# A change to a kernel

A Trainium2 kernel in raw Bass. Each change is traced through the code before it is run; then its result is given, and at the end why.

## The inputs

From the reference program:

~~~python
kernel_name = 'mk_macaron_d1_jaxref_r4_b288b8'
_drawn_inputs = setup_inputs
def setup_inputs(seed: int=0):
    np.random.seed(seed)
    _w = jnp.asarray
    def _L0_attn_setup():
        import jax, jax.numpy as jnp
        import numpy as np
        HIDDEN = 256
        HEADS = 16
        HEAD_DIM = HIDDEN // HEADS
        ROPE_BASE = 10000.0
        def _rope_cos_sin(seq_len, dim):
            inv_freq = 1.0 / ROPE_BASE ** (jnp.arange(0, dim, 2, dtype=jnp.float32) / dim)
            t = jnp.arange(seq_len, dtype=jnp.float32)
            freqs = jnp.einsum('i,j->ij', t, inv_freq)
            emb = jnp.concatenate([freqs, freqs], axis=-1)
            return (jnp.cos(emb), jnp.sin(emb))
        def _apply_rope(x, cos, sin):
            x1, x2 = (x[..., 0::2], x[..., 1::2])
            c = cos[..., :x1.shape[-1]]
            s = sin[..., :x1.shape[-1]]
            return jnp.concatenate([x1 * c - x2 * s, x1 * s + x2 * c], axis=-1)
        key = jax.random.key(seed)
        ks = jax.random.split(key, 9)
        B, S = (4, 512)
        lim = 1.0 / np.sqrt(HIDDEN)
        def lin(kw, kb):
            W = jax.random.uniform(kw, (HIDDEN, HIDDEN), jnp.float32, -lim, lim)
            b = jax.random.uniform(kb, (HIDDEN,), jnp.float32, -lim, lim)
            return (W, b)
        Wq, bq = lin(ks[0], ks[1])
        Wk, bk = lin(ks[2], ks[3])
        Wv, bv = lin(ks[4], ks[5])
        Wo, bo = lin(ks[6], ks[7])
        x = jax.random.normal(ks[8], (B, S, HIDDEN), jnp.float32)
        return {'x': x, 'Wq': Wq, 'bq': bq, 'Wk': Wk, 'bk': bk, 'Wv': Wv, 'bv': bv, 'Wo': Wo, 'bo': bo}
    _L0_attn_in = _L0_attn_setup()
    def _L0_ffn_setup():
        import jax, jax.numpy as jnp
        import numpy as np
        B, T, D, E, TOP_K = (4, 1024, 256, 8, 2)
        CAPACITY_FACTOR = 1.5
        key = jax.random.key(seed)
        k1, k2, k3 = jax.random.split(key, 3)
        x = jax.random.normal(k1, (B, T, D), dtype=jnp.float32)
        Wr = jax.random.normal(k2, (E, D), dtype=jnp.float32) * 0.02
        We = jax.random.normal(k3, (E, D, D), dtype=jnp.float32) * 0.02
        return {'x': x, 'Wr': Wr, 'We': We}
    _L0_ffn_in = _L0_ffn_setup()
    _d = {'L0_attn_x': _L0_attn_in['x'], 'L0_attn_Wq': _L0_attn_in['Wq'], 'L0_attn_bq': _L0_attn_in['bq'], 'L0_attn_Wk': _L0_attn_in['Wk'], 'L0_attn_bk': _L0_attn_in['bk'], 'L0_attn_Wv': _L0_attn_in['Wv'], 'L0_attn_bv': _L0_attn_in['bv'], 'L0_attn_Wo': _L0_attn_in['Wo'], 'L0_attn_bo': _L0_attn_in['bo'], 'L0_ffn_Wr': _L0_ffn_in['Wr'], 'L0_ffn_We': _L0_ffn_in['We']}
    _x0 = _d['L0_attn_x']
    _d['L0_attn_x'] = jax.random.normal(jax.random.fold_in(jax.random.key(seed), 1), (2, 4096, 256), dtype=_x0.dtype)
    del _x0
    return _d
def setup_inputs(seed=0):
    import zlib
    import numpy as np
    out = dict(_drawn_inputs(seed))
    spreads = {}
    factors = {'L0_attn_Wq': 8.0,
     'L0_attn_bq': 8.0,
     'L0_attn_Wk': 8.0,
     'L0_attn_bk': 8.0,
     'L0_attn_Wv': 6.153,
     'L0_attn_bv': 4.923,
     'L0_attn_bo': 3.107}
    for name, (base, spread) in spreads.items():
        noise = np.random.default_rng([zlib.crc32(name.encode()), seed]).standard_normal(out[name].shape)
        drawn = base * np.exp(spread * noise) if base else spread * noise
        out[name] = jnp.asarray(drawn.astype(out[name].dtype))
    for name, factor in factors.items():
        out[name] = (out[name] * factor).astype(out[name].dtype)
    return out
~~~

## The kernel

This version passes the check below. Parts that the changes do not touch are left out, as marked.

~~~python
import concourse.bass as bass
import numpy as np
from concourse import mybir
# ... lines 4 to 9 stand in the diff
P = 128
B, S, D = 2, 4096, 256
H, HD = 16, 16
E, TOPK = 8, 2
CAP = int(S * TOPK / E * 1.5) + 1
EPS = 1e-5
NC = D // P
NT = B * S // P
TG = 4
GT = TG * P
NG = NT // TG
GB = NG // B
SCALE = HD ** -0.5
DMA = 16
def hold(eng, sem, value, tick):
    eng.wait_ge(sem, value)
    eng.sem_inc(tick, 1)
class Chain:
    def __init__(self, eng, sem, per_round, rounds_done):
        self.eng, self.sem, self.per_round, self.n = eng, sem, per_round, 0
        self.base = rounds_done * per_round if rounds_done is not None else 0
    def add(self, ins):
        self.n += 1
        ins.then_inc(self.sem, 1)
    def settle(self):
        self.eng.wait_ge(self.sem, self.base + self.n)
    def step(self, ins):
        self.add(ins)
        self.settle()
# ... lines 39 to 42 left out
def norm_buffers(nc, ctx, name, ident, xnT, wr=None, logits=None):
    def sb(n, shape, dt=F32):
        return [ctx.enter_context(nc.sbuf_tensor(f"{name}_{n}{u}", shape, dt)) for u in range(2)]
    def sem(n):
        return nc.alloc_semaphore(f"{name}_{n}")
    nm = NormBuffers()
    nm.ident, nm.xnT, nm.wr, nm.logits = ident, xnT, wr, logits
    nm.xn, nm.xt = sb("xn", [P, TG, D]), sb("xt", [P, NC, GT])
    nm.stats, nm.mv = sb("stats", [P, TG, 6]), sb("mv", [P, TG, 2])
    nm.var, nm.root_, nm.r0, nm.r1, nm.rs = (sb(n, [P, TG]) for n in ("var", "root", "r0", "r1", "rs"))
    nm.pT = [ctx.enter_context(nc.psum_tensor(f"{name}_pT{c}", [P, GT], F32)) for c in range(NC)]
    if wr is not None:
        nm.pL = ctx.enter_context(nc.psum_tensor(f"{name}_pL", [P, TG * E], F32))
    nm.s_st = [sem(f"st{u}") for u in range(2)]
    nm.s_a = sem("stats")
    nm.s_b = sem("newton")
    nm.s_var = sem("var")
    nm.s_root = sem("root")
    nm.s_xn = sem("xn")
    nm.s_tr = sem("tr")
    nm.s_xt = sem("xt")
    nm.s_lg = sem("lg")
    nm.s_lc = sem("lc")
    nm.s_tick = sem("tick")
# ... lines 67 to 79 left out
        last = ve.bn_stats(nm.stats[u][:, i, :], x[:, i, :])
# ... lines 81 to 83 left out
        last = ve.bn_aggr(nm.mv[u][:, i, :], nm.stats[u][:, i, :])
# ... lines 85 to 102 left out
        last = ve.tensor_scalar(nm.xn[u][:, i, :], x[:, i, :], nm.mv[u][:, i, 0:1],
                                rs[:, i:i + 1], ALU.subtract, ALU.mult)
# ... lines 105 to 119 left out
        last = ac.activation(nm.xt[u][:, c, :], nm.pT[c][:, :], ACT.Copy)
# ... lines 121 to 142 left out
def norm_phase(nc, name, x, xnT, ident_in, Wr, logits):
    U = 4
    with ExitStack() as ctx:
        def sb(n, shape, dt=F32):
            return ctx.enter_context(nc.sbuf_tensor(f"{name}_{n}", shape, dt))
        def sem(n):
            return nc.alloc_semaphore(f"{name}_{n}")
# ... lines 150 to 153 left out
        nm = norm_buffers(nc, ctx, name + "_n", ident, xnT, wr, logits)
        with nc.Block() as block:
            @block.sync
            def _(sp):
                sp.dma_start(ident[:, :], ident_in).then_inc(s_c, DMA)
                sp.dma_start(wr[:, :, :], Wr).then_inc(s_c, DMA)
                def load(g, u):
                    sp.dma_start(xg[u][:, :, :], x[bass.ds(g, 1), :, :, :].rearrange("g p i d -> p (g i) d"))\
                      .then_inc(s_x[u], DMA)
# ... lines 163 to 217 left out
def route_phase(nc, name, logits, weight, consts, We, we, s_we):
    before_in, order_in = consts
    with ExitStack() as ctx:
        def sb(n, shape, dt=F32):
            return ctx.enter_context(nc.sbuf_tensor(f"{name}_{n}", shape, dt))
        N = NT * E
        before32 = sb("before32", [P, P])
        before = sb("before", [P, P], BF16)
# ... lines 226 to 239 left out
        s_c, s_ch, s_g, s_e, s_ma, s_mm = (nc.alloc_semaphore(f"{name}_{n}")
# ... lines 241 to 303 left out
def expert_phase(nc, name, x, xnT, we, s_we, weight, out, then=None):
    EP = 2
    NP = E // EP
    PAIRS = TG * NP
    STEPS = TG * E
    with ExitStack() as ctx:
        def sb(n, shape, dt=F32):
            return ctx.enter_context(nc.sbuf_tensor(f"{name}_{n}", shape, dt))
        def sem(n):
            return nc.alloc_semaphore(f"{name}_{n}")
# ... lines 314 to 317 left out
        ps = [ctx.enter_context(nc.psum_tensor(f"{name}_ps{k}", [P, EP * D], F32)) for k in range(NP)]
# ... lines 319 to 321 left out
        s_st = [sem(f"st{u}") for u in range(2)]
        s_mm = sem("mm")
        s_ac = sem("acc")
        s_tick = sem("tick")
        nm = None
# ... lines 327 to 336 left out
        with nc.Block() as block:
            @block.sync
            def _(sp):
                def load(g, u):
                    hold(sp, s_ac, g * STEPS + STEPS, s_tick)
                    sp.dma_start(xt[u][:, :, :], xnT[bass.ds(g, 1), :, :, :].rearrange("g p c t -> p (g c) t"))\
                      .then_inc(s_xt[u], DMA)
                    sp.dma_start(xg[u][:, :, :], x[bass.ds(g, 1), :, :, :].rearrange("g p i d -> p (g i) d"))\
                      .then_inc(s_x[u], DMA)
# ... lines 346 to 368 left out
            def _(pe):
# ... lines 370 to 372 left out
                def body(g, u, it, first):
                    pe.wait_ge(s_xt[u], it * DMA + DMA)
                    for i in range(TG):
                        for k in range(NP):
                            pe.wait_ge(s_ac, g * STEPS + (2 * STEPS + (i - 1) * E + (k + 1) * EP))
# ... lines 378 to 388 left out
            def _(ve):
                ve.sem_inc(s_ac, 2 * STEPS)
                for u in range(2):
                    ve.sem_inc(s_st[u], DMA)
                if nm:
                    norm_begin_vector(nm, ve)
                def body(g, u, it, first):
                    ve.wait_ge(s_x[u], it * DMA + DMA)
                    ve.wait_ge(s_st[u], it * DMA + DMA)
                    if nm:
                        ve.wait_ge(nm.s_xn, g + 1)
                    for i in range(TG):
                        for e in range(E):
                            n = i * E + e
                            if e % EP == 0:
                                ve.wait_ge(s_mm, g * PAIRS + (i * NP + e // EP + 1))
                            if e:
                                ve.wait_ge(s_ac, g * STEPS + (2 * STEPS + n))
                            src = xg if e == 0 else (acb, acc)[(e - 1) % 2]
                            dst = (acb, acc)[e % 2]
                            ve.scalar_tensor_tensor(
                                out=dst[u][:, i, :], in0=ps[e // EP][:, (e % EP) * D:(e % EP + 1) * D],
                                scalar=weight[:, bass.ds(g * TG + i, 1), e],
                                in1=src[u][:, i, :], op0=ALU.mult, op1=ALU.add).then_inc(s_ac, 1)
# ... lines 413 to 426 left out
                    groups(ac, body, lambda: norm_turned(nm, ac, NG - 1, NG // 2 - 1, 1))
def qkv_phase(nc, name, xnT, wts, biases, tables, parts, v_out):
    wqk_in, wv_in = wts
# ... lines 430 to 436 stand in the diff
        def sem(n):
            return nc.alloc_semaphore(f"{name}_{n}")
        wqk, wv = sb("wqk", [P, NC, 4, P]), sb("wv", [P, NC, D])
        bqk, bv, bs = sb("bqk", [P, 4]), sb("bv", [P, D]), sb("bs", [P, 4])
        xt = [sb(f"xt{r}", [P, NC, GT]) for r in range(R)]
        cs = [sb(f"cs{r}", [P, 2, GT]) for r in range(R)]
# ... lines 443 to 450 stand in the diff
        s_c = sem("const")
        s_bs = sem("bs")
        s_xt = [sem(f"xt{r}") for r in range(R)]
        s_cs = [sem(f"cs{r}") for r in range(R)]
        s_st = [sem(f"st{u}") for u in range(2)]
        s_sv = [sem(f"sv{u}") for u in range(2)]
        s_qk = sem("qk")
        s_v = sem("v")
        s_ev = sem("evac")
        s_vc = sem("vcopy")
        s_mu = sem("mult")
# ... lines 462 to 469 stand in the diff
            with eng.Fori(0, NG // R - 1) as it:
                for r in range(R):
# ... lines 472 to 474 left out
        def table(r):
            return [cs[r][:, k:k + 1, :].to_broadcast([P, 2, GT]) for k in range(2)]
        with nc.Block() as block:
            @block.sync
            def _(sp):
                for dst, src in ((wqk[:, :, :, :], wqk_in), (wv[:, :, :], wv_in), (bqk[:, :], bqk_in),
                                 (bv[:, :], bv_in)):
                    sp.dma_start(dst, src).then_inc(s_c, DMA)
                def load(g, r):
                    sp.dma_start(xt[r][:, :, :], xnT[bass.ds(g, 1), :, :, :].rearrange("g p c t -> p (g c) t"))\
                      .then_inc(s_xt[r], DMA)
                    for k, tab in enumerate((cos_in, sin_in)):
                        sp.dma_start(cs[r][:, k:k + 1, :], tab[:, bass.ds(g, 1), :]).then_inc(s_cs[r], DMA)
                for r in range(R):
                    load(r, r)
                def body(g, r, it, last):
                    u = r % 2
                    hold(sp, s_vc, g + 3, s_tick)
                    sp.dma_start(v_out[:, :, bass.ds(g, 1), :].rearrange("p h g n -> p h (g n)"),
                                 vt[u][:, :, :, :].rearrange("p h i d -> p h (i d)")).then_inc(s_sv[u], DMA)
                    hold(sp, s_lo, g + 2, s_tick)
                    for n in range(N_PARTS):
                        for half in range(2):
# ... lines 498 to 504 stand in the diff
                for u in range(2):
                    sp.wait_ge(s_st[u], DMA * (4 * N_PARTS * NG // 2 + 1))
# ... lines 507 to 527 left out
            def _(ac):
                ac.sem_inc(s_ev, 1)
                ac.wait_ge(s_c, 4 * DMA)
                ac.activation(bs[:, 0:2], bqk[:, 0:2], ACT.Copy, scale=SCALE)
                ac.activation(bs[:, 2:4], bqk[:, 2:4], ACT.Copy).then_inc(s_bs, 1)
                ac.wait_ge(s_bs, 1)
                def evacuate(g):
                    ac.wait_ge(s_qk, g + 1)
                    ac.wait_ge(s_r, g + 1)
                    for m in range(4):
                        dst = (ev, od)[m % 2]
                        act = ac.activation(dst[:, m // 2, :], pqk[m][:, :], ACT.Identity,
# ... lines 540 to 542 left out
                def body(g, r, it, last):
                    u = r % 2
                    ac.wait_ge(s_st[u], it * (4 * N_PARTS * DMA * R // 2) + (4 * N_PARTS * DMA * (r // 2) + DMA))
                    ac.wait_ge(s_r, g + 2)
# ... lines 547 to 558 stand in the diff
                    ve.sem_inc(s_st[u], DMA)
                    ve.sem_inc(s_sv[u], DMA)
                ve.wait_ge(s_c, 4 * DMA)
                def products(g, r, it):
# ... lines 563 to 565 left out
                    ve.wait_ge(s_r, g + 1)
                    ve.tensor_tensor(ec[:, :, :], ev[:, :, :], cos, ALU.mult)
# ... lines 568 to 574 stand in the diff
                def values(g, r, it):
                    u = r % 2
                    ve.wait_ge(s_v, g + 1)
                    ve.wait_ge(s_sv[u], it * (DMA * R // 2) + (DMA * (r // 2) + DMA))
                    for i in range(TG):
                        add = ve.tensor_tensor(
                            vt[u][:, :, i, :],
                            pv[2 * u + i // 2][:, (i % 2) * D:(i % 2 + 1) * D].rearrange("p (h d) -> p h d", d=HD),
                            bv[:, :].rearrange("p (h d) -> p h d", d=HD), ALU.add)
                    add.then_inc(s_vc, 1)
                products(0, 0, 0)
                rotate(0)
# ... lines 587 to 600 stand in the diff
                        values(*after)
                rounds(ve, body)
            @block.gpsimd
            def _(gp):
                def body(g, r, it, last):
                    cos, sin = table(r)
                    gp.wait_ge(s_cs[r], it * (2 * DMA) + 2 * DMA)
                    gp.wait_ge(s_ev, g + 2)
                    gp.wait_ge(s_r, g + 1)
                    gp.tensor_tensor(es[:, :, :], ev[:, :, :], sin, ALU.mult)
# ... lines 611 to 663 stand in the diff
        s_pv = sem("pv")
# ... lines 665 to 894 stand in the diff
    with ExitStack() as ctx:
        def sb(n, shape, dt=F32):
            return ctx.enter_context(nc.sbuf_tensor(f"{name}_{n}", shape, dt))
        def sem(n):
            return nc.alloc_semaphore(f"{name}_{n}")
        ident, wr = sb("ident", [P, P]), sb("wr", [P, NC, E])
        spread = sb("spread", [H, P])
        wo = sb("wo", [P, NC, D])
        bo_sb = sb("bo", [P, D])
        at = [sb(f"at{u}", [P, NC, GT]) for u in range(2)]
# ... lines 905 to 912 left out
        py = [ctx.enter_context(nc.psum_tensor(f"{name}_py{k}", [P, 2 * D], F32)) for k in range(4)]
# ... lines 914 to 920 left out
        s_st = [sem(f"st{u}") for u in range(2)]
# ... lines 922 to 926 left out
        s_tick = sem("tick")
        nm = norm_buffers(nc, ctx, name + "_n", ident, xnT, wr, logits)
        rows = att[0:HD, :, :, :].rearrange("d h b s -> (d h) b s").rearrange("(c p) b s -> p c b s", p=P)
        sums = att[HD:HD + 1, :, :, :].rearrange("o h b s -> (o h) b s")
        with nc.Block() as block:
            @block.sync
            def _(sp):
                sp.dma_start(alls[:, :], sums.rearrange("h b s -> (h b s)").rearrange("(p n) -> p n", p=P))\
                  .then_inc(s_sum, DMA)
                for dst, src in ((ident[:, :], ident_in), (wr[:, :, :], Wr), (spread[:, :], spread_in),
                                 (wo[:, :, :], Wo), (bo_sb[:, :], bo)):
                    sp.dma_start(dst, src).then_inc(s_c, DMA)
                def load(g, u):
                    tokens = bass.ds(g * GT, GT)
                    for c in range(NC):
                        sp.dma_start(at[u][:, c, :], rows[:, c, :, :].rearrange("p b s -> p (b s)")[:, tokens])\
                          .then_inc(s_at[u], DMA)
                    sp.dma_start(xg[u][:, :, :], x[bass.ds(g, 1), :, :, :].rearrange("g p i d -> p (g i) d"))\
                      .then_inc(s_x[u], DMA)
# ... lines 946 to 1020 left out
            def _(gp):
                gp.wait_ge(s_c, 5 * DMA)
                with gp.Fori(0, NG // 2) as it:
                    for u in range(2):
                        gp.wait_ge(s_x[u], it * DMA + DMA)
                        gp.wait_ge(s_o, it * 2 + (u + 1))
# ... lines 1027 to 1030 left out
            def _(ve):
                ve.sem_inc(s_an, 1)
                ve.sem_inc(s_o, 2)
                for u in range(2):
                    ve.sem_inc(s_st[u], DMA)
# ... lines 1036 to 1045 left out
                def body(g, u, it, nth):
# ... lines 1047 to 1050 left out
                    ve.wait_ge(s_st[u], it * DMA + DMA)
# ... lines 1052 to 1068 left out
def program(nc, x, w, c, out):
    def grouped(ap):
        return ap.rearrange("(g i p) d -> g p i d", i=TG, p=P)
    def dram(n, shape, dt=F32):
        return nc.dram_tensor(n, shape, dt, kind="Internal").ap()
# ... lines 1074 to 1084 stand in the diff
        def ffn(name, x, xnT, out, then=None):
            with nc.sbuf_tensor(f"{name}_we", [P, NC, E, D], F32) as we:
                s_we = nc.alloc_semaphore(f"{name}_we")
                route_phase(nc, name + "r", logits, weight, (c["before"], c["order"]), w["We"], we, s_we)
                expert_phase(nc, name + "e", x, xnT, we, s_we, weight, out, then)
        norm_phase(nc, "f1n", grouped(x), xnT[0], c["ident"], w["Wr"], logits)
# ... lines 1091 to 1097 stand in the diff
def shape_constants():
    inv_freq = (np.float32(1.0) / np.float32(10000.0) ** (np.arange(0, HD, 2, dtype=np.float32) / np.float32(HD)))
    angle = np.arange(S, dtype=np.float32)[:, None] * inv_freq.astype(np.float32)[None, :]
    rows = np.repeat(np.arange(HD // 2), H)
    def table(f):
        t = f(angle).astype(np.float32)[:, rows].T.reshape(P, GB, GT)
        return np.ascontiguousarray(np.concatenate([t] * B, axis=1))
# ... lines 1105 to 1112 left out
def kernel(L0_attn_x, L0_attn_Wq, L0_attn_bq, L0_attn_Wk, L0_attn_bk, L0_attn_Wv, L0_attn_bv,
# ... lines 1114 to 1120 left out
    X = {n: np.asarray(a) for n, a in dict(
# ... lines 1122 to 1144 left out
~~~

## The check

Each version is built for the chip and then run in the instruction-level simulator with its race detector on. The run must end, and the outputs must be finite and agree with the reference within bounds. A version can fail by a data race, a semaphore race, a deadlock, NaN or inf, wrong values, a read of memory that it has not written, or a refusal by the build. The simulator fills memory that was never written with NaN and refuses most reads of bytes that still belong to an earlier tile.

## Change 1, to the kernel above

~~~diff
--- before.py
+++ after.py
@@ -4,6 +4,7 @@
 from contextlib import ExitStack
 F32 = mybir.dt.float32
 BF16 = mybir.dt.bfloat16
+F32R = mybir.dt.float32r
 ALU = mybir.AluOpType
 ACT = mybir.ActivationFunctionType
 AX = mybir.AxisListType
@@ -430,7 +431,7 @@
     bqk_in, bv_in = biases
     cos_in, sin_in = tables
     R = 4
-    N_PARTS = 3
+    N_PARTS = 2
     with ExitStack() as ctx:
         def sb(n, shape, dt=F32):
             return ctx.enter_context(nc.sbuf_tensor(f"{name}_{n}", shape, dt))
@@ -443,8 +444,7 @@
         ev, od = sb("even", [P, 2, GT]), sb("odd", [P, 2, GT])
         ec, es, oc, os_ = (sb(n, [P, 2, GT]) for n in ("ec", "es", "oc", "os"))
         rot = sb("rot", [P, 2, 2, GT])
-        rest = sb("rest", [P, 2, 2, GT])
-        pt = [[sb(f"part{n}{u}", [P, 2, 2, GT], BF16) for n in range(N_PARTS)] for u in range(2)]
+        pt = [[sb(f"part{n}{u}", [P, 2, 2, GT], F32R) for n in range(N_PARTS)] for u in range(2)]
         vt = [sb(f"v{u}", [P, H, TG, HD]) for u in range(2)]
         pqk = [ctx.enter_context(nc.psum_tensor(f"{name}_pqk{k}", [P, GT], F32)) for k in range(4)]
         pv = [ctx.enter_context(nc.psum_tensor(f"{name}_pv{k}", [P, 2 * D], F32)) for k in range(4)]
@@ -462,8 +462,6 @@
         s_po = sem("pool")
         s_r = sem("rot")
         s_hi = sem("hi")
-        s_r1 = sem("rest")
-        s_mi = sem("mid")
         s_lo = sem("lo")
         s_tick = sem("tick")
         def rounds(eng, body):
@@ -498,7 +496,7 @@
                             for w in range(2):
                                 sp.dma_start(
                                     parts[w][n, half, :, bass.ds(g, 1), :].rearrange("p g t -> p (g t)"),
-                                    pt[u][n][:, half, w, :]).then_inc(s_st[u], DMA)
+                                    pt[u][n][:, half, w, :].bitcast(F32)).then_inc(s_st[u], DMA)
                     if not isinstance(g, int):
                         load(g + R, r)
                 rounds(sp, body)
@@ -547,12 +545,10 @@
                     ac.activation(pt[u][0][:, :, :, :], rot[:, :, :, :], ACT.Copy).then_inc(s_hi, 1)
                     if not last:
                         evacuate(g + 1)
-                    ac.wait_ge(s_r1, g + 2)
-                    ac.activation(pt[u][1][:, :, :, :], rest[:, :, :, :], ACT.Copy).then_inc(s_mi, 1)
                 rounds(ac, body)
             @block.vector
             def _(ve):
-                for s in (s_r, s_r1, s_lo):
+                for s in (s_r, s_lo):
                     ve.sem_inc(s, 1)
                 ve.sem_inc(s_vc, 2)
                 for u in range(2):
@@ -568,7 +564,7 @@
                     ve.tensor_tensor(os_[:, :, :], od[:, :, :], sin, ALU.mult).then_inc(s_mu, 1)
                 def rotate(g):
                     ve.wait_ge(s_mu, g + 1)
-                    ve.wait_ge(s_r1, g + 1)
+                    ve.wait_ge(s_lo, g + 1)
                     ve.tensor_tensor(rot[:, 0, :, :], ec[:, :, :], os_[:, :, :], ALU.subtract)
                     ve.wait_ge(s_po, g + 1)
                     ve.tensor_tensor(rot[:, 1, :, :], es[:, :, :], oc[:, :, :], ALU.add).then_inc(s_r, 1)
@@ -587,14 +583,10 @@
                 values(0, 0, 0)
                 def body(g, r, it, last):
                     u, after = r % 2, (g + 1, (r + 1) % R, it + (r + 1) // R)
-                    ve.wait_ge(s_hi, g + 1)
-                    ve.wait_ge(s_lo, g + 1)
-                    ve.tensor_tensor(rest[:, :, :, :], rot[:, :, :, :], pt[u][0][:, :, :, :],
-                                     ALU.subtract).then_inc(s_r1, 1)
                     if not last:
                         products(*after)
-                    ve.wait_ge(s_mi, g + 1)
-                    ve.tensor_tensor(pt[u][2][:, :, :, :], rest[:, :, :, :], pt[u][1][:, :, :, :],
+                    ve.wait_ge(s_hi, g + 1)
+                    ve.tensor_tensor(pt[u][1][:, :, :, :], rot[:, :, :, :], pt[u][0][:, :, :, :].bitcast(F32),
                                      ALU.subtract).then_inc(s_lo, 1)
                     if not last:
                         rotate(g + 1)
@@ -611,53 +603,57 @@
                     gp.tensor_tensor(oc[:, :, :], od[:, :, :], cos, ALU.mult).then_inc(s_po, 1)
                 rounds(gp, body)
 def attend_phase(nc, name, parts, v_in, out, rows_dram):
-    q_parts, k_parts = parts
-    NH = B * H
+    NPAIR = B * H // 2
+    PB = NPAIR // B
     QB = 512
-    QUAD = 4
-    QU = QUAD * QB
+    NQ = 2
+    QU = NQ * QB
     SB = S // QU
     KT = S // P
-    TQ = QU // P
-    KC = 2
-    TERMS = [(0, 0), (0, 1), (0, 2), (1, 0), (1, 1), (2, 0)]
+    TI = QU // P
+    CW = 2 * QB
+    CQ = S // CW
+    TQ = 2 * TI
+    TERMS = [(0, 0), (1, 0), (0, 1)]
     ROWS = HD * len(TERMS)
+    HALF = P // 2
     NB = 2
     NS = 3
     NX = 4
+    LAG = 2
+    QUAD = 2 * NQ
     TILES = KT * QUAD
-    COPY_AT = QUAD
-    SLOTS = TILES + 1
-    AHEAD = TILES // 4
-    PAIRS = TQ * S // (QB * KC)
+    COPY_AT = QUAD + 2
+    EVENTS = TILES + 1
+    E0 = 8
+    STEPS = TI * CQ
+    AHEAD = 8
+    RED = 2 * STEPS
     W = 32
-    CH = 6
+    CH = 3
     BL = 32
-    assert SLOTS % NS == 0 and KT % NX == 0 and PAIRS * KC == TILES and SB == 2
-    assert AHEAD % (S // QB) == 0 and AHEAD // KC > CH
+    assert EVENTS % NS == 0 and KT % NX == 0 and STEPS == KT and SB == 4 and PB == 8
     with ExitStack() as ctx:
         def sb(n, shape, dt=F32):
             return ctx.enter_context(nc.sbuf_tensor(f"{name}_{n}", shape, dt))
         def sem(n):
             return nc.alloc_semaphore(f"{name}_{n}")
-        Q = [sb(f"q{p}", [P, S], BF16) for p in range(NB)]
-        K = [sb(f"k{p}", [P, S], BF16) for p in range(NB)]
-        vst = [sb(f"vst{p}", [P, KT, HD]) for p in range(NB)]
-        V = [sb(f"v{p}", [P, KT, W]) for p in range(NB)]
-        Vl = sb("vlast", [P, W])
+        Q = [sb(f"q{p}", [P, S], F32R) for p in range(NB)]
+        K = [sb(f"k{p}", [P, S], F32R) for p in range(NB)]
+        vst = [sb(f"vst{p}", [P, 2, KT, HD]) for p in range(NB)]
+        V = [sb(f"v{p}", [P, 2, KT, W]) for p in range(NB)]
         Ex = [sb(f"ex{j}", [P, QB]) for j in range(NX * QUAD)]
         O = sb("o", [P, QB])
-        mx = sb("mx", [P, TQ, PAIRS // TQ])
-        nm, rest, rest2 = sb("nm", [P, TQ]), sb("rest", [P, TQ]), sb("rest2", [P, TQ])
-        m3 = sb("m3", [P, 2 * BL], BF16)
-        m3T = sb("m3T", [P, 2 * BL], BF16)
+        mx = sb("mx", [P, TQ, CQ])
+        nm = sb("nm", [P, TQ])
+        m2 = sb("m2", [P, 2 * TQ], F32R)
+        m2T = sb("m2T", [P, 2 * TQ])
         ps = [ctx.enter_context(nc.psum_tensor(f"{name}_s{k}", [P, QB], F32)) for k in range(NS)]
-        pm = [ctx.enter_context(nc.psum_tensor(f"{name}_m{k}", [P, KC * QB], F32)) for k in range(2)]
+        pm = [ctx.enter_context(nc.psum_tensor(f"{name}_m{k}", [P, CW], F32)) for k in range(2)]
         po = ctx.enter_context(nc.psum_tensor(f"{name}_po", [P, QB], F32))
         s_ld = [sem(f"load{p}") for p in range(NB)]
         s_lv = [sem(f"loadv{p}") for p in range(NB)]
         s_vh = sem("vh")
-        s_vl = sem("vl")
         s_one = sem("ones")
         s_s = sem("scores")
         s_e = sem("exp")
@@ -665,230 +661,231 @@
         s_m = sem("mtile")
         s_mr = sem("mred")
         s_ch = sem("chain")
-        s_m3 = sem("m3")
+        s_m2 = sem("m2")
         s_row = sem("rowout")
         s_mq = sem("mq")
         s_out = sem("out")
         s_tick = sem("tick")
-        LOADS = 2 * len(TERMS)
-        def slot(j):
-            return j if j < COPY_AT else j + 1
-        def load(sp, p, h):
-            for t, (a, b) in enumerate(TERMS):
-                rows = slice(HD * t, HD * (t + 1))
-                for dst, src in ((Q[p][rows, :], q_parts[a]), (K[p][rows, :], k_parts[b])):
-                    sp.dma_start(dst, src[:, bass.ds(h, 1), :].rearrange("r h s -> r (h s)"))\
-                      .then_inc(s_ld[p], DMA)
-            sp.dma_start(vst[p][:, :, :],
-                         v_in[:, bass.ds(h, 1), :].rearrange("p h n -> p (h n)").rearrange("p (k d) -> p k d", d=HD))\
-              .then_inc(s_lv[p], DMA)
-        def heads(eng, step):
-            full = (NH - 2) // NB
-            assert full * NB == NH - 2
+        LOADS = 2 * 2 * len(TERMS)
+        def head(k, w):
+            return (k % PB) * (2 * B) + k // PB + B * w
+        def event(t):
+            return t if t < COPY_AT else t + 1
+        def load(sp, p, k):
+            for w in range(2):
+                for t, (a, b) in enumerate(TERMS):
+                    rows = slice(HALF * w + HD * t, HALF * w + HD * (t + 1))
+                    for dst, src in ((Q[p][rows, :], q_parts[a]), (K[p][rows, :], k_parts[b])):
+                        sp.dma_start(dst.bitcast(F32), src[:, bass.ds(head(k, w), 1), :].rearrange("r h s -> r (h s)"))\
+                          .then_inc(s_ld[p], DMA)
+                sp.dma_start(vst[p][:, w, :, :],
+                             v_in[:, bass.ds(head(k, w), 1), :].rearrange("p h n -> p (h n)")
+                             .rearrange("p (k d) -> p k d", d=HD)).then_inc(s_lv[p], DMA)
+        q_parts, k_parts = parts
+        def pairs(eng, step):
+            full = (NPAIR - 2) // NB
+            assert full * NB == NPAIR - 2
             with eng.Fori(0, full) as n:
                 for r in range(NB):
                     step(r, n * NB + r, n, True)
-            step(0, NH - 2, full, True)
-            step(1, NH - 1, full, False)
+            step(0, NPAIR - 2, full, True)
+            step(1, NPAIR - 1, full, False)
         with nc.Block() as block:
             @block.sync
             def _(sp):
+                hold(sp, s_one, 2, s_tick)
                 load(sp, 0, 0)
-                def rows_of_max(p, sb_, w):
-                    hold(sp, s_m3, w + 3, s_tick)
-                    sp.dma_start(rows_dram[bass.ds(w, 1), :, :].rearrange("w p r -> p (w r)"), m3T[:, :])\
+                def rows_of_max(p, sb_, v):
+                    hold(sp, s_m2, v + 3, s_tick)
+                    sp.dma_start(rows_dram[bass.ds(v, 1), :, :].rearrange("w p r -> p (w r)"), m2T[:, :])\
                       .then_inc(s_row, DMA)
-                    hold(sp, s_row, w * DMA + 3 * DMA, s_tick)
-                    src = rows_dram[bass.ds(w, 1), :, :].rearrange("w (b c) r -> b (w c) r", b=P // BL)
-                    for k in range(3):
-                        c, half = TQ * k % BL, TQ * k // BL
-                        sp.dma_start(
-                            Q[p][ROWS + k:ROWS + k + 1, bass.ds(sb_ * QU, QU)]
-                            .rearrange("p (i b r) -> p i b r", b=P // BL, r=BL),
-                            src[:, c:c + TQ, half * BL:(half + 1) * BL].rearrange("b i r -> i b r").unsqueeze(0))\
-                          .then_inc(s_mq, DMA)
-                    hold(sp, s_mq, w * (3 * DMA) + 3 * DMA, s_tick)
+                    hold(sp, s_row, v * DMA + 3 * DMA, s_tick)
+                    src = rows_dram[bass.ds(v, 1), :, :].rearrange("w (b c) r -> b (w c) r", b=P // BL)
+                    for w in range(2):
+                        for n in range(2):
+                            row, c = HALF * w + ROWS + n, TQ * n + TI * w
+                            sp.dma_start(
+                                Q[p][row:row + 1, sb_ * QU:(sb_ + 1) * QU].bitcast(F32)
+                                .rearrange("p (i b r) -> p i b r", b=P // BL, r=BL),
+                                src[:, c:c + TI, :].rearrange("b i r -> i b r").unsqueeze(0)).then_inc(s_mq, DMA)
+                    hold(sp, s_mq, v * (4 * DMA) + 4 * DMA, s_tick)
                 rows_of_max(0, 0, 0)
-                def step(r, h, n, more):
+                hold(sp, s_one, 4, s_tick)
+                def step(r, k, n, more):
                     if more:
-                        hold(sp, s_pv, h * (SB * KT) + (NX - 1 + 1), s_tick)
-                        hold(sp, s_vh, h + 1, s_tick)
-                        load(sp, 1 - r, h + 1)
+                        hold(sp, s_s, k * (SB * TILES) + 1, s_tick)
+                        hold(sp, s_vh, k + 1, s_tick)
+                        load(sp, 1 - r, k + 1)
                     for sb_ in range(SB):
-                        u = h * SB + sb_
+                        u = k * SB + sb_
                         if sb_ < SB - 1:
                             rows_of_max(r, sb_ + 1, u + 1)
                         elif more:
                             rows_of_max(1 - r, 0, u + 1)
-                        hold(sp, s_e, u * SLOTS + (SLOTS + COPY_AT + 1 + NS), s_tick)
-                        for g in range(QUAD):
-                            sp.dma_start(out[:, bass.ds(h, 1), bass.ds(sb_ * QU + g * QB, QB)]
-                                         .rearrange("d h s -> d (h s)"),
-                                         O[W * g:W * g + HD + 1, :]).then_inc(s_out, DMA)
-                heads(sp, step)
-                sp.wait_ge(s_out, (NH * SB + 2) * QUAD * DMA)
+                        hold(sp, s_e, u * EVENTS + (EVENTS + COPY_AT + 1 + E0), s_tick)
+                        for g in range(NQ):
+                            for w in range(2):
+                                t = W * (2 * g + w)
+                                sp.dma_start(out[:, bass.ds(head(k, w), 1), sb_ * QU + g * QB:sb_ * QU + (g + 1) * QB]
+                                             .rearrange("d h s -> d (h s)"),
+                                             O[t:t + HD + 1, :]).then_inc(s_out, DMA)
+                pairs(sp, step)
+                sp.wait_ge(s_out, (NPAIR * SB + 2) * QUAD * DMA)
             @block.gpsimd
             def _(gp):
                 for p in range(NB):
-                    gp.memset(V[p][:, :, :], 0.0)
-                gp.memset(Vl[:, :], 1.0)
-                for j in range(QUAD):
-                    last = gp.memset(Ex[(NX - 1) * QUAD + j][:, :], 1.0)
+                    for w in range(2):
+                        gp.memset(K[p][HALF * w + BL:HALF * (w + 1), :].bitcast(F32), 1.0).then_inc(s_one, 1)
+                        gp.wait_ge(s_one, 2 * p + w + 1)
+                for p in range(NB):
+                    gp.memset(V[p][:, :, :, :], 0.0)
+                for j in range(LAG * QUAD):
+                    last = gp.memset(Ex[(NX - LAG) * QUAD + j][:, :], 1.0)
                 last.then_inc(s_one, 1)
-                gp.wait_ge(s_one, 1)
+                gp.wait_ge(s_one, 5)
                 for p in range(NB):
-                    last = gp.memset(V[p][:, :, HD:HD + 1], 1.0)
+                    last = gp.memset(V[p][:, :, :, HD:HD + 1], 1.0)
                 last.then_inc(s_one, 1)
-                gp.wait_ge(s_one, 2)
-                for p in range(NB):
-                    last = gp.memset(K[p][ROWS:ROWS + 3, :], 1.0)
-                last.then_inc(s_one, 1)
-                gp.wait_ge(s_one, 3)
+                gp.wait_ge(s_one, 6)
                 def fill(p, n):
-                    hold(gp, s_lv[p], n * DMA + DMA, s_tick)
-                    gp.tensor_copy(V[p][:, :, 0:HD], vst[p][:, :, :]).then_inc(s_vh, 1)
+                    hold(gp, s_lv[p], n * (2 * DMA) + 2 * DMA, s_tick)
+                    gp.tensor_copy(V[p][:, :, :, 0:HD], vst[p][:, :, :, :]).then_inc(s_vh, 1)
                 fill(0, 0)
-                def step(r, h, n, more):
-                    hold(gp, s_pv, h * (SB * KT) + (NX - 1 + 1), s_tick)
-                    hold(gp, s_vh, h + 1, s_tick)
-                    gp.tensor_copy(Vl[:, :], V[r][:, KT - 1, :]).then_inc(s_vl, 1)
+                def step(r, k, n, more):
                     if more:
+                        hold(gp, s_pv, k * (SB * KT) + (LAG + LAG), s_tick)
                         fill(1 - r, n + r)
-                heads(gp, step)
+                pairs(gp, step)
             @block.tensor
             def _(pe):
-                pe.sem_inc(s_pv, NX - 1)
-                pe.sem_inc(s_vl, 1)
-                pe.wait_ge(s_one, 2)
-                def max_chunk(k, p, column, w):
-                    c = k % (S // QB)
-                    if c % KC == 0:
-                        pe.wait_ge(s_mr, w * PAIRS + (k // KC + 1))
-                    ins = pe.matmul(pm[(k // KC) % 2][:, (c % KC) * QB:(c % KC + 1) * QB],
-                                    Q[p][0:ROWS, bass.ds(column, P)],
-                                    K[p][0:ROWS, c * QB:(c + 1) * QB], start=True, stop=True)
-                    if c % KC == KC - 1:
+                pe.sem_inc(s_pv, LAG)
+                pe.sem_inc(s_s, 1)
+                def max_chunk(m, half, p, base, v):
+                    i, c, w = m // CQ, m % CQ, half // 2
+                    h = half % 2
+                    if h == 0:
+                        pe.wait_ge(s_mr, v * RED + (2 * m + w + 1))
+                    rows = slice(HALF * w, HALF * w + ROWS)
+                    ins = pe.matmul(pm[w][:, h * QB:(h + 1) * QB],
+                                    Q[p][rows, base + i * P:base + (i + 1) * P],
+                                    K[p][rows, c * CW + h * QB:c * CW + (h + 1) * QB], start=True, stop=True)
+                    if h == 1:
                         ins.then_inc(s_m, 1)
-                def find(k, r, sb_, u, more, loaded):
-                    ahead = sb_ + 1 + (k + AHEAD) // TILES
-                    k = (k + AHEAD) % TILES
+                def find(j, half, r, sb_, u, more, loaded):
+                    ahead = sb_ + 1 + (j + AHEAD) // STEPS
+                    m = (j + AHEAD) % STEPS
                     if ahead >= SB and not more:
                         return
-                    if ahead == SB and k == 0:
+                    if ahead == SB and m == 0 and half == 0:
                         hold(pe, *loaded, s_tick)
-                    max_chunk(k, r if ahead < SB else 1 - r,
-                              ahead % SB * QU + k // (S // QB) * P, u + (ahead - sb_))
-                def times_v(v, j, start=None, stop=None):
-                    for g in range(QUAD):
-                        last = pe.matmul(po[W * g:W * (g + 1), :], v, Ex[QUAD * (j % NX) + g][:, :],
-                                         start=(j == 0) if start is None else start,
-                                         stop=(j == KT - 1) if stop is None else stop)
+                    max_chunk(m, half, r if ahead < SB else 1 - r, ahead % SB * QU, u + (ahead - sb_))
+                def score(t, j, g, w, p, sb_, u):
+                    rows = slice(HALF * w, HALF * w + ROWS + 2)
+                    pe.wait_ge(s_e, u * EVENTS + (event(t) - NS + 1 + E0))
+                    pe.matmul(ps[event(t) % NS][:, :], K[p][rows, j * P:(j + 1) * P],
+                              Q[p][rows, sb_ * QU + g * QB:sb_ * QU + (g + 1) * QB],
+                              start=True, stop=True).then_inc(s_s, 1)
+                def times_v(p, j, start, stop):
+                    for g in range(NQ):
+                        for w in range(2):
+                            t = 2 * g + w
+                            last = pe.matmul(po[W * t:W * (t + 1), :], V[p][:, w, j, :], Ex[QUAD * (j % NX) + t][:, :],
+                                             start=start, stop=stop)
                     return last
-                def last_quad(u, set_apart):
-                    pe.wait_ge(s_vl, set_apart)
-                    pe.wait_ge(s_e, u * SLOTS + NS)
-                    times_v(Vl[:, :], KT - 1).then_inc(s_pv, 1)
-                def unit(p, sb_, u, h, more, loaded):
-                    pe.wait_ge(s_mq, u * (3 * DMA) + 3 * DMA)
+                def unit(p, sb_, u, more, loaded):
+                    pe.wait_ge(s_mq, u * (4 * DMA) + 4 * DMA)
                     for j in range(KT):
-                        for g in range(QUAD):
-                            k = j * QUAD + g
-                            pe.wait_ge(s_e, u * SLOTS + (slot(k) + 1))
-                            pe.matmul(ps[slot(k) % NS][:, :], K[p][0:ROWS + 3, j * P:(j + 1) * P],
-                                      Q[p][0:ROWS + 3, sb_ * QU + g * QB:sb_ * QU + (g + 1) * QB],
-                                      start=True, stop=True).then_inc(s_s, 1)
-                            find(k, p, sb_, u, more, loaded)
-                        if j == 0:
-                            last_quad(u, h + sb_ + 1)
-                        else:
-                            pe.wait_ge(s_e, u * SLOTS + (max(slot(QUAD * j - 1), COPY_AT) + 1 + NS))
-                            times_v(V[p][:, j - 1, :], j - 1).then_inc(s_pv, 1)
-                times_v(Vl[:, :], NX - 1, True, False)
+                        for half in range(2):
+                            w = 1 - half
+                            for g in range(NQ):
+                                find(j, 2 * half + g, p, sb_, u, more, loaded)
+                                score(QUAD * j + 2 * half + g, j, g, w, p, sb_, u)
+                            if half == 0:
+                                if j < LAG:
+                                    old = KT + j - LAG
+                                    pe.wait_ge(s_e, u * EVENTS + (event(QUAD * old + QUAD - 1) + 1 + E0 - EVENTS))
+                                    times_v(p if sb_ else 1 - p, old, False, j == LAG - 1).then_inc(s_pv, 1)
+                                else:
+                                    pe.wait_ge(s_e, u * EVENTS + (max(event(QUAD * (j - LAG) + QUAD - 1),
+                                                                      COPY_AT if j == LAG else 0) + 1 + E0))
+                                    times_v(p, j - LAG, j == LAG, False).then_inc(s_pv, 1)
+                pe.wait_ge(s_one, 6)
+                times_v(1, KT - 1, True, False)
                 pe.wait_ge(s_ld[0], LOADS * DMA)
-                with pe.Fori(0, (TILES + AHEAD) // (S // QB)) as i:
-                    for c in range(S // QB):
-                        if c % KC == 0:
-                            pe.wait_ge(s_mr, i * (S // QB // KC) + (c // KC + 1))
-                        ins = pe.matmul(pm[(c // KC) % 2][:, (c % KC) * QB:(c % KC + 1) * QB],
-                                        Q[0][0:ROWS, bass.ds(i * P, P)],
-                                        K[0][0:ROWS, c * QB:(c + 1) * QB], start=True, stop=True)
-                        if c % KC == KC - 1:
-                            ins.then_inc(s_m, 1)
-                pe.wait_ge(s_one, 3)
-                def step(r, h, n, more):
-                    hold(pe, s_vh, h + 1, s_tick)
+                for m in range(STEPS + AHEAD):
+                    for half in (0, 2, 1, 3):
+                        max_chunk(m % STEPS, half, 0, m // STEPS * QU, m // STEPS)
+                def step(r, k, n, more):
+                    hold(pe, s_vh, k + 1, s_tick)
                     loaded = s_ld[1 - r], (n + r) * (LOADS * DMA) + LOADS * DMA
                     for sb_ in range(SB):
-                        unit(r, sb_, h * SB + sb_, h, more, loaded)
-                heads(pe, step)
-                last_quad(NH * SB, NH + 1)
+                        unit(r, sb_, k * SB + sb_, more, loaded)
+                pairs(pe, step)
+                for j in range(LAG):
+                    pe.wait_ge(s_e, NPAIR * SB * EVENTS + (event(QUAD * (KT + j - LAG) + QUAD - 1) + 1 + E0 - EVENTS))
+                    times_v(1, KT + j - LAG, False, j == LAG - 1).then_inc(s_pv, 1)
             @block.scalar
             def _(ac):
-                ac.sem_inc(s_e, NS)
+                ac.sem_inc(s_e, E0)
                 def take_output(u):
-                    ac.wait_ge(s_pv, u * KT + (NX - 1 + 1))
+                    ac.wait_ge(s_pv, u * KT + 2 * LAG)
                     ac.wait_ge(s_out, u * (QUAD * DMA) + QUAD * DMA)
                     ac.activation(O[:, :], po[:, :], ACT.Copy).then_inc(s_e, 1)
                 def unit(u):
-                    for k in range(TILES):
-                        if k % QUAD == 0:
-                            ac.wait_ge(s_pv, u * KT + (k // QUAD + 1))
-                        ac.wait_ge(s_s, u * TILES + (k + 1))
-                        ac.activation(Ex[k % (NX * QUAD)][:, :], ps[slot(k) % NS][:, :], ACT.Exp)\
+                    for t in range(TILES):
+                        j, half, g = t // QUAD, t % QUAD // 2, t % 2
+                        if t % QUAD == 0:
+                            ac.wait_ge(s_pv, u * KT + (j - NX + 2 * LAG + 1))
+                        ac.wait_ge(s_s, u * TILES + (t + 2))
+                        ac.activation(Ex[QUAD * (j % NX) + 2 * g + 1 - half][:, :], ps[event(t) % NS][:, :], ACT.Exp)\
                           .then_inc(s_e, 1)
-                        if k == COPY_AT - 1:
+                        if t == COPY_AT - 1:
                             take_output(u)
-                def step(r, h, n, more):
+                def step(r, k, n, more):
                     with ac.Fori(0, SB) as sb_:
-                        unit(h * SB + sb_)
-                heads(ac, step)
-                take_output(NH * SB)
-                ac.wait_ge(s_e, NH * SB * SLOTS + (NS + 1))
+                        unit(k * SB + sb_)
+                pairs(ac, step)
+                take_output(NPAIR * SB)
+                ac.wait_ge(s_e, NPAIR * SB * EVENTS + (E0 + 1))
                 ac.sem_inc(s_e, COPY_AT)
             @block.vector
             def _(ve):
                 ve.sem_inc(s_mr, 2)
                 ve.sem_inc(s_out, 2 * QUAD * DMA)
                 ve.sem_inc(s_row, 2 * DMA)
-                ve.sem_inc(s_m3, 1)
-                ve.memset(m3[:, :], 0.0)
+                ve.sem_inc(s_m2, 1)
                 ve.memset(nm[:, :], 0.0).then_inc(s_ch, 1)
-                def find_max(k, w):
+                def find_max(k, v):
+                    m, w = k // 2, k % 2
                     if k == 0:
-                        ve.wait_ge(s_ch, w * CH + 1)
-                    ve.wait_ge(s_m, w * PAIRS + (k + 1))
-                    per = PAIRS // TQ
-                    ve.tensor_reduce(out=mx[:, k // per, k % per:k % per + 1], in_=pm[k % 2][:, :],
-                                     op=ALU.max, axis=AX.X).then_inc(s_mr, 1)
-                def split(n, w):
-                    ve.wait_ge(s_ch, w * CH + (n + 1))
-                    part = [m3[:, TQ * k:TQ * (k + 1)] for k in range(3)]
+                        ve.wait_ge(s_ch, v * CH + 1)
+                    ve.wait_ge(s_m, v * RED + (k + 1))
+                    i, c = w * TI + m // CQ, m % CQ
+                    ve.tensor_reduce(out=mx[:, i, c:c + 1], in_=pm[w][:, :], op=ALU.max, axis=AX.X)\
+                      .then_inc(s_mr, 1)
+                def split(n, v):
+                    ve.wait_ge(s_ch, v * CH + (n + 1))
+                    high, low = m2[:, 0:TQ], m2[:, TQ:2 * TQ]
                     if n == 0:
-                        ve.wait_ge(s_m3, w + 1)
-                        ve.tensor_copy(part[0], nm[:, :]).then_inc(s_ch, 1)
+                        ve.wait_ge(s_m2, v + 1)
+                        ve.tensor_copy(high, nm[:, :]).then_inc(s_ch, 1)
                     if n == 1:
-                        ve.tensor_tensor(rest[:, :], nm[:, :], part[0], ALU.subtract).then_inc(s_ch, 1)
+                        ve.tensor_tensor(low, nm[:, :], high.bitcast(F32), ALU.subtract).then_inc(s_ch, 1)
                     if n == 2:
-                        ve.tensor_copy(part[1], rest[:, :]).then_inc(s_ch, 1)
-                    if n == 3:
-                        ve.tensor_tensor(rest2[:, :], rest[:, :], part[1], ALU.subtract).then_inc(s_ch, 1)
-                    if n == 4:
-                        ve.tensor_copy(part[2], rest2[:, :]).then_inc(s_ch, 1)
-                    if n == 5:
-                        ve.wait_ge(s_row, w * DMA + DMA)
-                        ve.transpose(m3T[:, :], m3[:, :]).then_inc(s_m3, 1)
-                def unit(w):
-                    for k in range(PAIRS):
-                        find_max(k, w)
+                        ve.wait_ge(s_row, v * DMA + DMA)
+                        ve.transpose(m2T[:, :], m2[:, :].bitcast(F32)).then_inc(s_m2, 1)
+                def unit(v):
+                    for k in range(RED):
+                        find_max(k, v)
                         if k < CH:
-                            split(k, w)
-                    ve.wait_ge(s_mr, w * PAIRS + (PAIRS + 2))
+                            split(k, v)
+                    ve.wait_ge(s_mr, v * RED + (RED + 2))
                     ve.tensor_reduce(out=nm[:, :], in_=mx[:, :, :], op=ALU.max, axis=AX.X, negate=True)\
                       .then_inc(s_ch, 1)
-                with ve.Fori(0, NH * SB) as w:
-                    unit(w)
-                for k in range(CH):
-                    split(k, NH * SB)
+                with ve.Fori(0, NPAIR * SB) as v:
+                    unit(v)
+                for n in range(CH):
+                    split(n, NPAIR * SB)
 def out_phase(nc, name, x, att, rec_dram, Wo, bo, consts, out, then):
     ident_in, spread_in = consts
     xnT, Wr, logits = then
@@ -1074,11 +1071,11 @@
     x1 = dram("after_ffn1", (NG, P, TG, D))
     x2 = dram("after_attention", (NG, P, TG, D))
     xnT = [dram(f"normalised{k}", (NG, P, NC, GT)) for k in range(3)]
-    qk = [dram(f"{n}_parts", (3, 2, P, NG, GT), BF16) for n in "qk"]
+    qk = [dram(f"{n}_parts", (2, 2, P, NG, GT)) for n in "qk"]
     vd = dram("v_by_head", (P, H, NG, TG * HD))
     att = dram("attended", (HD + 1, H, B, S))
     recs = dram("reciprocals", (H, B, S))
-    rows = dram("max_rows", (B * H * S // 2048, P, 64), BF16)
+    rows = dram("max_rows", (B * H * S // 2048, P, 32))
     with ExitStack() as ctx:
         logits = ctx.enter_context(nc.sbuf_tensor("logits", [P, NT * E], F32))
         weight = ctx.enter_context(nc.sbuf_tensor("weight", [P, NT, E], F32))
@@ -1091,7 +1088,7 @@
         ffn("f1", grouped(x), xnT[0], x1, (c["ident"], xnT[1]))
         qkv_phase(nc, "ap", xnT[1], (w["Wqk"], w["Wv"]), (w["bqk"], w["bv"]), (c["cos"], c["sin"]), qk, vd)
         attend_phase(nc, "at",
-                     [[t[k].rearrange("f (j h) (b g) t -> (f j) (h b) (g t)", h=H, b=B) for k in range(3)] for t in qk],
+                     [[t[k].rearrange("f (j h) (b g) t -> (f j) (h b) (g t)", h=H, b=B) for k in range(2)] for t in qk],
                      vd.rearrange("p h (b g) n -> p (h b) (g n)", b=B), att.rearrange("d h b s -> d (h b) s"), rows)
         out_phase(nc, "ao", x1, att, recs, w["Wo"], w["bo"], (c["ident"], c["spread"]), x2, (xnT[2], w["Wr"], logits))
         ffn("f2", x2, xnT[2], grouped(out))
~~~

### Trace

1. The hunks in order.
 - The name `F32R` is added.
 - qkv: `N_PARTS` 3→2; `rest`, `s_r1` and `s_mi` go; `pt` becomes F32R; the part DMAs bitcast to F32.
 - ScalarE loses its second copy. VectorE loses the `rest` subtract, and `rotate` waits on `s_lo`.
 - attend: heads run in pairs on partitions 0-63 and 64-127. New items are three terms, `LAG`, `E0`, per-head `pm[w]`, two max rows, `m2`/`m2T` and new counts, among them those on s_e, s_s, s_pv, s_ch and s_mq.
 - program: `qk` and `rows` become F32 with new shapes.

2. qkv buffers. `pt` was 6 × 4 KiB and `rest` 8 KiB, 32 KiB together. `pt` is now 4 × 8 KiB = 32 KiB, so there is no growth. All printed uses of s_r1 and s_mi are removed with their increments.

3. qkv order. Does `rotate(g+1)` overwrite `rot` early? It waits `s_lo, g + 2` (s_lo starts at 1), which the subtract of g provides. That subtract waited on `s_hi, g + 1`, so ScalarE's read of `rot` is also done.
 - VectorE's write of `pt[u][1]` has no s_st wait of its own. `s_hi` comes from a ScalarE copy that waited on s_st[u], so the earlier DMAs have ended.
 - The DMA waits `s_lo, g + 2`, which covers both parts. s_st takes 8 DMAs per group, and every formula uses 4*N_PARTS.
 - `products(g+1)` before the s_hi wait overwrites only `ec`/`os_`, guarded by `s_r, g + 2`. Closed.

4. Constants. QU=1024, SB=4, KT=32, TI=8, CW=1024, CQ=4, TQ=16, ROWS=48, TILES=128, EVENTS=129, STEPS=32, RED=64, NPAIR=16, PB=8. The asserts hold: 129 % 3 = 0, 32 % 4 = 0, 32 = 32. `full` = 7.

5. Space. PSUM: ps takes 3 banks, pm 2 × 2, po 1, total 8. SBUF: Q and K 64 KiB, vst 8, V 16, Ex 32, O 2, about 122 KiB plus small tiles and the outer logits and weight, far under 208 KiB.

6. Head index. `head(k, w)` = 4(k%8) + k//8 + 2w. With layout (h b), k=0 gives 0 and 2, heads 0 and 1 of batch 0; k=15 gives 29 and 31. Load, V and output all use it. Runtime `%` and `//` on a loop expression cannot be judged from printed code.

7. Rows. Terms fill 0-47 and 64-111; scores read 50 rows, adding 48-49 or 112-113. K's are set to 1.0 by the memsets of 32-63 and 96-127, which precede the loads through `hold(sp, s_one, 2` and `4`. Q's come from the four mq DMAs. Uninitialised reads? Rows 50-63 are never read.

8. Max rows. `m2` has 32 columns, high then low; both are written before the first transpose, so losing the memset is harmless. m2T[32b+c, r] = m2[32b+r, c]. The DMA takes c = 16n + 8w + i and writes token 128i + 32b + r to row 64w + 48 + n. This agrees with mx index `w * TI + m // CQ`.

9. Chain counts, CH=3. s_ch starts at 1. Unit 0: copy →2, subtract →3, transpose raises s_m2 to 2, the final reduce →4. Unit 1's first wait is 4. Its transpose makes s_m2 3, which rows_of_max(0) awaits. The transpose at v+2 waits s_row 16v+48, met after DMA v (initial 32). v=63 is served by the trailing splits. Closed.

10. Preamble and pm. s_mr starts at 2. m=0 needs 1 and 2; m=1 needs 3 and 4, after reductions 0 and 1, whose s_m increments come in order w=0, w=1. The order 0,2,1,3 keeps that. 40 steps reach unit 1's m=7, so 80 s_m; the transposition of unit 1 needs 67. Does this stall? No. In unit u, finds cover v=u+1 from m=8 and v=u+2 m=0..7, so every later max row is available before unit u+1.

11. Scores. Event e of unit u ends at s_e = 8+129u+e+1. Score t waits for event(t)-3, the last user of its bank (for t=8 it is the copy, which comes after that user). First trips need 6, 7, 8 against the initial 8. s_s starts at 1; ScalarE waits u*128+t+2, exactly score t. The tile order is w=1 first, and `2 * g + 1 - half` gives 2g+w. Closed.

12. Row tiles. The Trainium skill's PSUM page says different row tiles must not write one bank at the same time. pm[w] belongs to one row tile always. A ps bank passes between tiles only after the exp has read it. po is written by full 128-row matmuls into four quadrants. Closed.

13. Lag of two. s_pv starts at 2. Old tiles at j=0,1 wait s_e 129u+4 and 129u+8: for u=0 both are met by E0. The copy after t=5 waits s_pv 32u+4, given after t=4,5 are scored at j=1. Score t=6 needs event 4, t=7 event 5, t=8 the copy: no cycle. At j=2 the start matmul waits 129u+15, after the copy.

14. Ex reuse. At j ScalarE waits 32u+j+1. times_v(j-4) leaves 2+32u+(j-4)+3 = 32u+j+1. At j=0, tile 28 of the previous unit leaves 32u+1. Slots 8-15 are preset to ones before PE passes `s_one, 6`; slots 0-7 are written by exp before use.

15. Reload. Load of k+1 waits s_s = 512k+1, all pair k-1 scores. Its max matmuls are issued earlier, and the Trainium skill's TensorE page states that matmuls complete in program order. V refill waits s_pv 128k+4, after the two lagged tiles reading V[1-r]. vst waits s_vh. s_ld is 12 × 16 = 192 per load; s_lv 32. PE holds `loaded` at sb_=2, j=24, and sp issued that load at the start of the step. No deadlock.

16. Output. The copy at unit u waits s_out 64u+64 = 128+64(u-1), all earlier output DMAs. The last: s_pv 2048+4 after the trailing lagged tiles, s_e 8256+9, plus 6 gives 8256+15, what sp awaits at u=63.

17. Legality. DMAs use bitcast F32 on both ends, so no cast on the SP queue, which would be barred. F32R operands start at partition 0 or 64 with 128 columns. VectorE and ScalarE write the parts as F32R; loads move the bits. Values: high and low recover the score apart from the low×low term, and the max uses the same three terms. The Trainium skill does not say how many bits F32R keeps; this and a builder rule on rounded operands remain open.

18. Every count and buffer closes. The riskiest new access is the reload of Q/K over pair k-1, closed by `hold(sp, s_s, k * (SB * TILES) + 1, s_tick)`. The residual risk is a build refusal of an F32R view, or its precision. The forecast is a pass.

Verdict before the run: it passes the check (chance of passing: 82 in 100).

### Result

The version passed the check. It also gave the right result on a Trainium2 chip.

## Why change 1 passed

A near version failed with a data race:

~~~text
RaceCondition: Serialization hazard (Pool instruction with Q7 core 0 writing SBUF partitions 32-47 then Pool instruction with Q7 core 2 writing SBUF partitions 32-47): the earlier instruction is Pool instruction #42 and engine Pool is only synchronized with Pool instructions through #39 when the current instruction issues; two Q7 cores both reading, or both writing, the same 16 SBUF partitions at the same time can corrupt data and hang the Pool engine (seen on trn2 hardware). Make the Pool engine wait for the earlier instruction's completion before it issues the current one.
Earlier instruction:
[cut]
~~~

From that version to this one:

~~~diff
--- before.py
+++ after.py
@@ -694,5 +694,5 @@
             @block.sync
             def _(sp):
-                hold(sp, s_one, 1, s_tick)
+                hold(sp, s_one, 2, s_tick)
                 load(sp, 0, 0)
                 def rows_of_max(p, sb_, v):
@@ -711,5 +711,5 @@
                     hold(sp, s_mq, v * (4 * DMA) + 4 * DMA, s_tick)
                 rows_of_max(0, 0, 0)
-                hold(sp, s_one, 2, s_tick)
+                hold(sp, s_one, 4, s_tick)
                 def step(r, k, n, more):
                     if more:
@@ -736,6 +736,6 @@
                 for p in range(NB):
                     for w in range(2):
-                        last = gp.memset(K[p][HALF * w + BL:HALF * (w + 1), :].bitcast(F32), 1.0)
-                    last.then_inc(s_one, 1)
+                        gp.memset(K[p][HALF * w + BL:HALF * (w + 1), :].bitcast(F32), 1.0).then_inc(s_one, 1)
+                        gp.wait_ge(s_one, 2 * p + w + 1)
                 for p in range(NB):
                     gp.memset(V[p][:, :, :, :], 0.0)
@@ -743,9 +743,9 @@
                     last = gp.memset(Ex[(NX - LAG) * QUAD + j][:, :], 1.0)
                 last.then_inc(s_one, 1)
-                gp.wait_ge(s_one, 3)
+                gp.wait_ge(s_one, 5)
                 for p in range(NB):
                     last = gp.memset(V[p][:, :, :, HD:HD + 1], 1.0)
                 last.then_inc(s_one, 1)
-                gp.wait_ge(s_one, 4)
+                gp.wait_ge(s_one, 6)
                 def fill(p, n):
                     hold(gp, s_lv[p], n * (2 * DMA) + 2 * DMA, s_tick)
@@ -810,5 +810,5 @@
                                                                       COPY_AT if j == LAG else 0) + 1 + E0))
                                     times_v(p, j - LAG, j == LAG, False).then_inc(s_pv, 1)
-                pe.wait_ge(s_one, 4)
+                pe.wait_ge(s_one, 6)
                 times_v(1, KT - 1, True, False)
                 pe.wait_ge(s_ld[0], LOADS * DMA)
~~~

The easiest place to break was the Pool preamble. The K memsets start at partitions 32 and 96 (`HALF * w + BL`); the next Pool work, `gp.memset(V[p][:, :, :, :], 0.0)`, starts at 0. Q7 cores are counted from the operand's start, so core 0 writes 32-47 in a K memset and core 2 writes 32-47 in a V memset. That the tensors differ does not help.

The rule comes from the message: two Q7 cores must not both read, or both write, the same 16 partitions at the same time, so Pool must wait for the earlier instruction. The Trainium skill's GPSIMD page adds that consecutive Pool instructions are no barrier between cores.

The near version had no Pool wait between K and V memsets, and only the `w=1` memset of each `p` incremented `s_one`. The message has Pool synchronized through #39 while #42 may still be writing. The pair is likely the K[1] memset of 32-63 and the first V memset.

Here every K memset increments, and `gp.wait_ge(s_one, 2 * p + w + 1)` follows: values 1 to 4, all before V. The later Pool operands of this phase start at 0, so each core keeps its own partitions. The thresholds moved along: `sp` at 2 and 4, Pool at 5 and 6, `pe` at 6.

The trace in hindsight. No step states a falsehood that bears on the result. The forecast rested on the closed counts of steps 9 to 16, which recount correctly. The omission is Pool against Pool: step 7 orders the K memsets only before the loads, and step 18 says "Every count and buffer closes" though no step tests which core writes which partitions or quotes the wait after each K memset. Step 18 also names the Q/K reload as the riskiest access, while the near version's run shows the preamble was the fragile place.

The result settles the two stated doubts: runtime `%` and `//` in `head` (step 6), and the F32R views and their precision (step 17), in the simulator and in the reported chip run.

To carry over. When a change adds Pool instructions starting at a partition other than 0, work out each Q7 core's partitions from every operand's start, and look for a Pool wait before the next Pool instruction in which another core touches the same 16, even in a different tensor.
